# A change to a kernel

A Trainium2 kernel in raw Bass. Each change is traced through the code before it is run; then its result is given, and at the end why.

## The kernel

This version passes the check below. Parts that the changes do not touch are left out, as marked.

~~~python
import math
from contextlib import ExitStack
import numpy as np
import concourse.bass as bass
from concourse import mybir
F32 = mybir.dt.float32
BF16 = mybir.dt.bfloat16
F16 = mybir.dt.float16
I32 = mybir.dt.int32
ALU = mybir.AluOpType
ACT = mybir.ActivationFunctionType
AX = mybir.AxisListType.X
P = 128
# ... lines 14 to 16 left out
LN_EPS = 1e-05
class Sizes:
    def __init__(self, x, dst, Wk, Wa, w_time):
        self.N, self.IN = x.shape
        self.E = dst.shape[0]
        self.T, _, self.PROJ = Wk.shape
        self.TD = w_time.shape[0]
        self.OUT = Wa.shape[1] // 2
        self.H = 4
# ... lines 26 to 31 stand in the diff
        self.NBT = -(-used // (2 * self.B)) * 2
        self.NTT = self.NBT * self.B
        self.CN = self.N // P
        self.CE = self.E // P
        self.REST = self.E - self.CE * P
        self.SG = 16
        self.LN = self.SG // 2
# ... lines 39 to 49 left out
        self.KW = self.PROJ + self.TD
        self.TW = self.KW + self.DK + self.PROJ
# ... lines 52 to 62 left out
def chain(eng, sem, base=0):
    n = [0]
    def link(ins):
        n[0] += 1
        ins.then_inc(sem, 1)
        eng.wait_ge(sem, base + n[0])
    return link, n
def bc(ap, axis, count):
    shape = list(ap.shape)
    shape.insert(axis, count)
    return ap.unsqueeze(axis).broadcast_to(shape)
class Scope:
    held = []
    def __init__(self, nc, ctx, tag):
        self.nc, self.ctx, self.tag = nc, ctx, tag
    def sb(self, name, shape, dt=F32):
        return self.ctx.enter_context(self.nc.sbuf_tensor(f"{self.tag}_{name}", shape, dt))
    def pb(self, name, shape=(P, 512), dt=F32):
        return self.ctx.enter_context(self.nc.psum_tensor(f"{self.tag}_{name}", list(shape), dt))
    def sem(self, name):
        self.held.append(self.nc.alloc_semaphore(f"{self.tag}_{name}"))
        return self.held[-1]
    @classmethod
    def retire(cls, nc):
        nc.clear_and_free_semaphores(cls.held)
        cls.held = []
        nc.all_engine_barrier()
def constants(nc, k, S):
    with ExitStack() as ctx:
        s = Scope(nc, ctx, "const")
        ramp_i = s.sb("ramp_i", [P, P], I32)
        s_pool = s.sem("pool")
        s_dve = s.sem("dve")
        block = ctx.enter_context(nc.Block())
        @block.gpsimd
        def _(pool):
            link, _ = chain(pool, s_pool)
            link(nc.gpsimd.memset(k.ident[:], 0.0))
            link(nc.gpsimd.affine_select(out=k.ident[:], in_=k.ident[:], compare_op=ALU.not_equal, fill=1.0,
                                         base=0, pattern=[[-1, P]], channel_multiplier=1))
            link(nc.gpsimd.iota(ramp_i[:], pattern=[[1, P]], base=0, channel_multiplier=0))
            link(nc.gpsimd.memset(k.ones[:], 1.0))
            link(nc.gpsimd.affine_select(out=k.below[:], in_=k.ones[:], compare_op=ALU.is_gt, fill=0.0,
                                         base=0, pattern=[[1, P]], channel_multiplier=-1))
        @block.vector
        def _(dve):
            link, _ = chain(dve, s_dve)
            dve.wait_ge(s_pool, 3)
# ... lines 111 to 117 stand in the diff
    parts = [(t, min(t + per, T)) for t in range(0, T, per)]
    with ExitStack() as ctx:
        s = Scope(nc, ctx, "group")
        ty = s.sb("ty", [P, NO], I32)
        ids = s.sb("ids", [P, NO], I32)
        none = s.sb("none", [P, NTT], I32)
        one = s.sb("one", [P, T, NO])
# ... lines 125 to 127 left out
        st = s.sb("st", [P, 6, T])
# ... lines 129 to 137 left out
        s_ids, s_ty, s_none, s_in, s_n, s_dve, s_one, s_sum, s_addr, s_scat, s_out = [
            s.sem(n) for n in ("ids", "ty", "none", "in", "n", "dve", "one", "sum", "addr", "scat", "out")]
        block = ctx.enter_context(nc.Block())
        NIN = 16 * ((CN > 0) + (RN > 0))
        @block.sync
        def _(sp):
            sp.wait_ge(s_ty, 1)
            if CN:
                sp.dma_start(ty[:, 0:CN], ntype[0:CN * P].rearrange("(p c) -> p c", p=P)).then_inc(s_in, 16)
            if RN:
                sp.dma_start(ty[0:RN, CN:CN + 1], ntype[CN * P:N].unsqueeze(1)).then_inc(s_in, 16)
            sp.wait_ge(s_none, 1)
            sp.dma_start(slots.rearrange("(p c) o -> p (c o)", p=P), none[:]).then_inc(s_n, 16)
# ... lines 151 to 156 stand in the diff
            if CN:
                nc.gpsimd.iota(ids[:, 0:CN], pattern=[[1, CN]], base=0, channel_multiplier=CN).then_inc(s_ids, 1)
            if RN:
                nc.gpsimd.iota(ids[:, CN:NO], pattern=[[0, 1]], base=CN * P, channel_multiplier=1).then_inc(s_ids, 1)
            pool.wait_ge(s_n, 16)
            pool.wait_ge(s_addr, 1)
            pool.wait_ge(s_ids, (CN > 0) + (RN > 0))
            for c in range(NO):
                nc.gpsimd.indirect_dma_start(slots, bass.IndirectOffsetOnAxis(addr[:, c:c + 1], 0), ids[:, c:c + 1], None,
                                             bounds_check=last_slot, oob_is_err=False).then_inc(s_scat, 16)
            pool.wait_ge(s_scat, 16 * NO)
        @block.tensor
        def _(pe):
            pe.wait_ge(s_one, 1)
            for n, (a, b) in enumerate(parts):
                w = (b - a) * NO
                x = one[:, a:b, :].rearrange("p t c -> p (t c)")
                nc.tensor.matmul(pB[n][:, 0:w], k.below[:], x, start=True, stop=True)
                last = nc.tensor.matmul(pC[n][:, 0:w], k.ones[:], x, start=True, stop=True)
            last.then_inc(s_sum, 1)
        @block.vector
        def _(dve):
            link, _ = chain(dve, s_dve)
            nc.vector.memset(ty[:], T).then_inc(s_ty, 1)
            nc.vector.memset(none[:], N).then_inc(s_none, 1)
# ... lines 182 to 184 left out
            nc.vector.tensor_tensor(one[:], bc(ty[:], 1, T), bc(k.ramp[:, 0:T], 2, NO), ALU.is_equal).then_inc(s_one, 1)
# ... lines 186 to 189 left out
            flat = "p t c -> p (t c)"
# ... lines 191 to 217 left out
def tile_types(nc, k, S, eng, n):
    _, types = nc.values_load_multi_w_load_instructions(
        k.ttype[0:1, bass.ds(n * S.B, S.B)], engines=[eng.engine], min_val=0, max_val=S.T - 1,
        skip_runtime_bounds_check_because="a tile's type")
    return types
def in_turns(eng, count, body):
    if count > 2:
        with eng.Fori(0, count // 2 - 1) as i:
            body(2 * i, 0, i, True)
# ... lines 227 to 266 stand in the diff
            def gather_x(n, h):
                pool.wait_ge(s_idx, n + 1)
                pool.sem_inc(s_turn, 1)
                for j in range(B):
                    nc.gpsimd.indirect_dma_start(xr[h][:, j, :], None, x, bass.IndirectOffsetOnAxis(idx[h][:, j:j + 1], 0),
                                                 bounds_check=last_node, oob_is_err=False).then_inc(s_g[h], 16)
            def body(n, h, turn, more):
                if more:
                    gather_x(n + 1, 1 - h)
                pool.wait_ge(s_kv, n + 1)
                pool.sem_inc(s_turn, 1)
                for j in range(B):
                    nc.gpsimd.indirect_dma_start(table, bass.IndirectOffsetOnAxis(idx[h][:, j:j + 1], 0), kv[h][:, j, :], None,
                                                 bounds_check=last_node, oob_is_err=False).then_inc(s_sc[h], 16)
            nc.gpsimd.memset(xr[1][:], 0.0)
            nc.gpsimd.memset(xr[0][:], 0.0).then_inc(s_clr, 1)
            pool.wait_ge(s_clr, 1)
# ... lines 284 to 286 left out
        def _(dve):
            link, _ = chain(dve, s_dve)
            dve.wait_ge(s_w, 16 * (3 * KC + 3))
# ... lines 290 to 299 left out
            nc.vector.memset(W[:, :, :, PROJ:QO], 0.0).then_inc(s_wq, 1)
        @block.tensor
        def _(pe):
            pe.wait_ge(s_wq, 1)
            def body(n, h, turn, more):
                types = tile_types(nc, k, S, nc.tensor, n)
                pe.wait_ge(s_g[h], 16 * B * (turn + 1))
                pe.wait_ge(s_xTc, 2 * n)
                for j in range(B):
                    for c in range(KC):
                        last = nc.tensor.transpose(pT[j // 2][:, j % 2, c * P:(c + 1) * P], xr[h][:, j, c * P:(c + 1) * P], k.ident[:])
                    if j % 2:
                        last.then_inc(s_xT, 1)
                pe.wait_ge(s_kv, n)
                for j in range(B):
                    if j % 2 == 0:
                        pe.wait_ge(s_xTc, 2 * n + j // 2 + 1)
# ... lines 317 to 320 left out
                    nc.tensor.matmul(pP[j][:, 0:WN], k.ones[0:1, :], bias[:].rearrange("p t n -> p (t n)")[:, bass.ds(types[j] * WN, WN)],
                                     start=False, stop=True).then_inc(s_p, 1)
            in_turns(pe, NBT, body)
        @block.scalar
        def _(act):
            def stage(n, h, turn):
                act.wait_ge(s_sc[h], 16 * B * turn)
                nc.scalar.activation(idx[h][:], k.nodes[:, bass.ds(n * B, B)], ACT.Copy).then_inc(s_idx, 1)
            def body(n, h, turn, more):
# ... lines 330 to 345 left out
        last = nc.vector.tensor_tensor(oh_hi[:, par, d], bc(piece[:, d, 1, bass.ds(col, S.SG)], 1, S.NO), ramp_hi[:], ALU.is_equal)
    return last
def sort_edges(nc, k, S, src, dst, edge_attr, recs, otile1, bys):
    CT, SG, NO = S.CT, S.SG, S.NO
# ... lines 350 to 365 left out
def count_owners(nc, k, S, src, dst, edge_attr, recs, otile1, own, piece, inval, ln, ramp_hi, oh_lo, oh_hi, tri, sel, block4, base):
    CT, CE, REST, SG, NO, NT, NPC = S.CT, S.CE, S.REST, S.SG, S.NO, S.NT, S.NPC
    NG = CT // SG
    LN = S.LN
    TC = -(-NT // 4)
    assert TC <= 512
    with ExitStack() as ctx:
# ... lines 373 to 379 left out
        st = s.sb("st", [P, 5, NO])
# ... lines 381 to 395 left out
        s_in, s_ea, s_dve, s_c, s_oh, s_h, s_hc, s_o, s_oc, s_ot, s_rec, s_pad, s_prep = [
            s.sem(n) for n in ("in", "ea", "dve", "c", "oh", "h", "hc", "o", "oc", "ot", "rec", "pad", "prep")]
        block = ctx.enter_context(nc.Block())
# ... lines 399 to 418 left out
        def _(act):
            act.wait_ge(s_ea, 32 if REST else 16)
            nc.scalar.activation(ln[:], ea[:, :, 0:3], ACT.Ln, bias=1.0)
# ... lines 422 to 526 left out
def place_edges(nc, k, S, recs, bys, own, piece, inval, ln, ramp_hi, oh_lo, oh_hi, tri, sel, block4, base):
    CT, SG, NO, NT, REC, LN = S.CT, S.SG, S.NO, S.NT, S.REC, S.LN
# ... lines 529 to 532 left out
    with ExitStack() as ctx:
# ... lines 534 to 550 left out
        pT = s.pb("pT", [P, LN, P], BF16)
# ... lines 552 to 554 left out
        s_stage, s_oh, s_rowp, s_rows, s_tps, s_tlo, s_l, s_selr, s_addr, s_link, s_turn, s_rec, s_whole = [
            s.sem(n) for n in ("stage", "oh", "rowp", "rows", "tps", "tlo", "l", "selr", "addr", "link", "turn", "rec", "whole")]
        s_b, s_eq, s_cnt, s_cur, s_low = [[s.sem(f"{n}{d}") for d in range(2)] for n in ("b", "eq", "cnt", "cur", "low")]
# ... lines 558 to 561 left out
        block = ctx.enter_context(nc.Block())
        @block.scalar
        def _(act):
            def stage(g, par):
                nc.scalar.activation(own_g[:, par], own[:, :, bass.ds(g * SG, SG)], ACT.Copy)
                nc.scalar.activation(piece_g[:, par, 0:4 * SG].rearrange("p (d a t) -> p d a t", d=2, a=2), piece[:, :, :, bass.ds(g * SG, SG)], ACT.Copy).then_inc(s_stage, 1)
# ... lines 568 to 580 left out
            def body(g, par, i, more):
# ... lines 582 to 603 left out
            def transposes(g, par, u):
                pe.wait_ge(s_oh, g + 1)
                pe.wait_ge(s_tlo, U * g + u)
                for t in range(LN):
                    last = nc.tensor.transpose(pT[:, t, :], oh_lo[:, par, u % 2, :, u // 2 * LN + t], k.ident_b[:])
                last.then_inc(s_tps, 1)
# ... lines 610 to 714 left out
            def body(g, par, i, more):
                pool.wait_ge(s_rec, g + 1)
                pool.wait_ge(s_addr, g + 2)
                pool.sem_inc(s_turn, 1)
                for t in range(SG):
                    nc.gpsimd.indirect_dma_start(recs, bass.IndirectOffsetOnAxis(addr[:, par, 0, t:t + 1], 0),
                                                 rec[:, par, t, :], None, bounds_check=last_slot,
                                                 oob_is_err=False).then_inc(s_scat[par], 16)
                pad(pad_at[:, par, :], s_scat[par])
# ... lines 724 to 727 left out
def angle_table(nc, k, S, s, w_time, b_time, blk):
    G, TD, REC = S.G, S.TD, S.REC
    F3 = 3 * TD
    wb = s.sb("wb", [1, 2 * TD])
    bq = s.sb("bq", [1, F3])
    s_w, s_dve, s_blk = s.sem("w"), s.sem("dve"), s.sem("blk")
    block = s.ctx.enter_context(nc.Block())
# ... lines 735 to 746 left out
    def _(dve):
        link, _ = chain(dve, s_dve)
        link(nc.vector.memset(blk[:], 0.0))
        dve.wait_ge(s_w, 32)
        link(nc.vector.tensor_scalar(wb[:, 0:2 * TD], wb[:, 0:2 * TD], 1.0 / (2 * math.pi), None, ALU.mult))
        nc.vector.tensor_scalar(bq[:].rearrange("p (a b) -> p a b", a=3), bc(wb[:, TD:2 * TD], 1, 3), 0.25, None, ALU.add).then_inc(s_blk, 1)
# ... lines 753 to 756 left out
def exchange(nc, k, S, w_time, b_time, table, recs, spill, mid, runs, bys):
    NT, G, DK, PROJ, TD, H, NO, N, RC, REC = S.NT, S.G, S.DK, S.PROJ, S.TD, S.H, S.NO, S.N, S.RC, S.REC
# ... lines 759 to 766 left out
    RW = TD + S.TW + TD
    RQ = TD + S.KW
    R = 3
    PER = 12
# ... lines 771 to 779 left out
        row = [s.sb(f"row{n}", [P, G, RW]) for n in range(R)]
        kc = [s.sb(f"kc{n}", [P, G, KE]) for n in range(2)]
        pb = [s.sb(f"pb{n}", [P, G, RC]) for n in range(R)]
        rec = [s.sb(f"rec{n}", [P, G, REC]) for n in range(4)]
        at = [s.sb(f"at{n}", [P, G, H + 1]) for n in range(2)]
        of = [s.sb(f"of{n}", [P, G], I32) for n in range(R)]
# ... lines 786 to 791 left out
        pG = [s.pb(f"pG{n}") for n in range(3)]
# ... lines 793 to 796 left out
        (s_tab, s_oh, s_ot, s_otc, s_gat, s_ev, s_own, s_att, s_dve, s_sco, s_clr, s_turn, s_lob, s_of, s_lt, s_ltc, s_sin, s_sinv, s_q) = [
            s.sem(n) for n in ("tab", "oh", "ot", "otc", "gat", "ev", "own", "att", "dve", "sco", "clr", "turn", "lob", "of",
                               "lt", "ltc", "sin", "sinv", "q")]
        s_u, s_tu, s_fr, s_as = [[s.sem(f"{n}{h}") for h in range(2)] for n in ("u", "tu", "fr", "as")]
        s_row, s_v, s_mid, s_fwd = [[s.sem(f"{n}{h}") for h in range(R)] for n in ("row", "v", "mid", "fwd")]
        s_rec = [s.sem(f"rec{h}") for h in range(4)]
        block = ctx.enter_context(nc.Block())
# ... lines 804 to 845 left out
            def gathers(n, i, j):
                q = ring(j, R)
                pool.wait_ge(s_of, n + 1)
                pool.wait_ge(s_v[q], 16 * turn_of(i, j, R, PER))
                pool.sem_inc(s_turn, 1)
                for t in range(G):
                    nc.gpsimd.indirect_dma_start(row[q][:, t, TD:TD + S.TW], None, table,
                                                 bass.IndirectOffsetOnAxis(of[q][:, t:t + 1], 0),
                                                 bounds_check=last_node, oob_is_err=False).then_inc(s_row[q], 16)
# ... lines 855 to 1042 left out
def softmax(nc, k, S, d, att_d, keys, alpha_d, mid=None, bys=None):
# ... lines 1044 to 1046 left out
    with ExitStack() as ctx:
# ... lines 1048 to 1062 left out
        s_in, s_a, s_dve, s_sub, s_exp, s_c, s_t, s_e, s_f, s_k, s_x = [
            s.sem(n) for n in ("in", "a", "dve", "sub", "exp", "c", "t", "e", "f", "k", "x")]
        if bys is not None:
            s_turn = s.sem("turn")
            pb = [s.sb(f"pb{n}", [P, S.LATER, S.RC]) for n in range(8)]
            s_pb, s_sc = [[s.sem(f"{n}{j}") for j in range(8)] for n in ("pb", "sc")]
        block = ctx.enter_context(nc.Block())
# ... lines 1070 to 1072 left out
        def _(sp):
            kv = keys.rearrange("t e -> (t e)")
# ... lines 1075 to 1117 left out
        def _(act):
            if bys is not None:
                for n in range(S.AHEAD):
                    if n >= 8:
                        act.wait_ge(s_sc[n % 8], 16 * S.LATER * (n // 8))
                    nc.scalar.dma_start(pb[n % 8][:], mid[:, n * S.G + S.NOW:(n + 1) * S.G, :]).then_inc(s_pb[n % 8], 16)
            for h in range(H):
                act.wait_ge(s_sub, h + 1)
                nc.scalar.activation(a[:, h, :], a[:, h, :], ACT.Exp, scale=SCALE).then_inc(s_exp, 1)
# ... lines 1127 to 1167 left out
def to_runs(nc, k, S, s, d, crd, keys, att_d, load=None):
    NT, H, NB = S.NT, S.H, S.NB
# ... lines 1170 to 1177 left out
    s_r, s_dve, s_sp, s_key, s_t, s_c, s_kt, s_kc, s_o = [s.sem(n) for n in ("r", "dve", "sp", "key", "t", "c", "kt", "kc", "o")]
    block = s.ctx.enter_context(nc.Block())
# ... lines 1180 to 1205 left out
        link, _ = chain(dve, s_dve)
# ... lines 1207 to 1227 left out
    def _(act):
        for n, bs in enumerate(keyed):
            act.wait_ge(s_kt, n + 1)
            for j, b in enumerate(bs):
                last = nc.scalar.activation(keyT[0:width(b), b, :], pK[n % 2][0:width(b), j, :], ACT.Copy)
            last.then_inc(s_kc, 1)
        for n, bs in enumerate(loads):
            act.wait_ge(s_t, n + 1)
            nc.scalar.activation(attT[:, bs[0]:bs[0] + len(bs), :], pA[n % 2][:, 0:len(bs), :], ACT.Copy).then_inc(s_c, 1)
def weights(nc, k, S, d, alpha_d, al, tiles=None, of=None):
    NB, H = S.NB, S.H
    with ExitStack() as ctx2:
        s2 = Scope(nc, ctx2, f"al{d}")
        alT = s2.sb("alT", [P, NB, P])
        s_i, s_t, s_c, s_o = s2.sem("i"), s2.sem("t"), s2.sem("c"), s2.sem("o")
        pA = [s2.pb(f"pA{n}", [P, 4, P]) for n in range(2)]
        block = ctx2.enter_context(nc.Block())
        loads = [list(range(b, min(b + 4, NB))) for b in range(0, NB, 4)]
        @block.sync
        def _(sp):
            sp.dma_start(alT[:], alpha_d.rearrange("(b t) h e -> (t h) b e", t=32)).then_inc(s_i, 16)
            if tiles is not None:
                sp.dma_start(tiles[:], of).then_inc(s_o, 16)
                sp.wait_ge(s_o, 16)
        @block.tensor
        def _(pe):
            pe.wait_ge(s_i, 16)
            for n, bs in enumerate(loads):
                if n >= 2:
                    pe.wait_ge(s_c, n - 1)
                for j, b in enumerate(bs):
                    last = nc.tensor.transpose(pA[n % 2][:, j, :], alT[:, b, :], k.ident[:])
                last.then_inc(s_t, 1)
        @block.scalar
        def _(act):
            for n, bs in enumerate(loads):
                act.wait_ge(s_t, n + 1)
                nc.scalar.activation(al[:, bs[0] * 32:(bs[-1] + 1) * 32, :].rearrange("p t h -> p (t h)"),
                                     pA[n % 2][:, 0:len(bs), :].rearrange("p b e -> p (b e)"), ACT.Copy).then_inc(s_c, 1)
def aggregate(nc, k, S, s2, d, rows_v, head, al, total, crd=None, mid=None, bys=None):
    NT, G, DK, H, VW, NO = S.NT, S.G, S.DK, S.H, S.VW, S.NO
    NS = NT // G
    AW = VW + H
    HG = G // 2
    row = [s2.sb(f"row{n}", [P, G, AW]) for n in range(4)]
# ... lines 1273 to 1278 left out
    s_w, s_p, s_add, s_oh, s_neg, s_off, s_den, s_al, s_x = [s2.sem(n) for n in ("w", "p", "add", "oh", "neg", "off", "den", "al", "x")]
    block = s2.ctx.enter_context(nc.Block())
# ... lines 1281 to 1283 left out
    if bys is not None:
        pb = [s2.sb(f"pb{n}", [P, S.LATER, S.RC]) for n in range(4)]
        s_pb, s_sc = [[s2.sem(f"{n}{j}") for j in range(4)] for n in ("pb", "sc")]
        s_turn = s2.sem("turn")
# ... lines 1288 to 1300 left out
    def _(pool):
        if bys is not None:
            last_slot = nc.gpsimd.to_reg(P * S.NT - 1)
            with pool.Fori(0, (NS - SKIP) // 4) as i:
                for j in range(4):
                    pool.wait_ge(s_pb[j], 16 * (i + 1))
                    pool.sem_inc(s_turn, 1)
                    for t in range(S.LATER):
                        forward(nc, S, pb[j], t, bys, last_slot).then_inc(s_sc[j], 16)
# ... lines 1310 to 1330 left out
    def _(pe):
        def step(n, j, i, left):
# ... lines 1333 to 1336 left out
            for t in range(G):
# ... lines 1338 to 1341 left out
                if t % 2:
                    last.then_inc(s_p, 1)
        rounds(pe, step)
    @block.scalar
    def _(act):
        def scores_back():
            if bys is not None:
                v = bys.rearrange("(p c) f -> p c f", p=P)
                for j in range(4):
                    act.wait_ge(s_sc[j], 16 * S.LATER * ((NS - SKIP) // 4))
                for a in range(0, NT, NT // 8):
                    nc.scalar.dma_start(crd[:, a:a + NT // 8, :], v[:, a:a + NT // 8, S.SC:S.SC + H + 1]).then_inc(s_x, 16)
        def step(n, j, i, left):
            h = j % 2
            nc.scalar.activation(neg[h][:], k.lo[:, bass.ds(n * G, G)], ACT.Copy, scale=-1.0).then_inc(s_neg, 1)
            nc.scalar.activation(row[j][:, :, VW:AW], al[:, bass.ds(n * G, G), :], ACT.Copy).then_inc(s_al, 1)
# ... lines 1358 to 1362 left out
            act.wait_ge(s_p, n * HG)
            nc.scalar.activation(oh[h][:], off[:], ACT.Relu, bias=1.0, scale=-1.0).then_inc(s_oh, 1)
        rounds(act, step, scores_back)
        if bys is not None:
            act.wait_ge(s_x, 16 * 8)
    @block.vector
    def _(dve):
        nc.vector.memset(den[:], 0.0).then_inc(s_p, HG)
        nc.vector.memset(total[:], 0.0).then_inc(s_add, 2 * HG)
        def weigh(n, j, i):
            dve.wait_ge(s_v[j], 16 * (i + 1))
            r = row[j][:, :, head:head + H * DK].rearrange("p t (h f) -> p t h f", h=H)
            nc.vector.tensor_tensor(r, r, bc(al[:, bass.ds(n * G, G), :], 3, DK), ALU.mult).then_inc(s_w, 1)
        def add(n, j):
# ... lines 1377 to 1379 left out
            for q in range(HG):
                dve.wait_ge(s_p, (n + 1) * HG + q + 1)
# ... lines 1382 to 1391 left out
        link, _ = chain(dve, s_den)
        sums = total[:].rearrange("p (o f) -> p o f", f=AW)
        link(nc.vector.tensor_scalar(den[:], sums[:, :, VW:AW], 1e-16, None, ALU.add))
        link(nc.vector.reciprocal(den[:], den[:]))
        for h in range(H):
            part = sums[:, :, head + h * DK:head + (h + 1) * DK]
            last = nc.vector.tensor_tensor(part, part, bc(den[:, :, h], 2, DK), ALU.mult)
        if d:
            link(last)
            e0 = 0 if head else H * DK
# ... lines 1402 to 1581 stand in the diff
    mid = nc.dram_tensor("mid", [P, S.NT, S.RC], F32, kind="Internal").ap()
    bys = nc.dram_tensor("bys", [P * S.NT, S.RC], F32, kind="Internal").ap()
    runs = nc.dram_tensor("runs", [P, S.NT, S.H + 1], F32, kind="Internal").ap()
    otile1 = nc.dram_tensor("otile1", [1, S.NT], I32, kind="Internal").ap()
    keys = [nc.dram_tensor(f"keys{d}", [S.NT2, P], F32, kind="Internal").ap() for d in range(2)]
    att = [nc.dram_tensor(f"att{d}", [S.NT2, S.H, P], F32, kind="Internal").ap() for d in range(2)]
    alpha = [nc.dram_tensor(f"alpha{d}", [S.NT2, S.H, P], F32, kind="Internal").ap() for d in range(2)]
    with ExitStack() as ctx:
        s = Scope(nc, ctx, "kept")
        k = Kept()
        k.ident = s.sb("ident", [P, P])
        k.ident_b = s.sb("ident_b", [P, P], BF16)
        k.ramp = s.sb("ramp", [P, P])
        k.ones = s.sb("ones", [P, P])
        k.below = s.sb("below", [P, P])
        k.nodes = s.sb("nodes", [P, S.NTT], I32)
# ... lines 1598 to 1605 stand in the diff
            k.otile = [s2.sb("otile0", [1, S.NT], I32)]
            sort_edges(nc, k, S, src, dst, edge_attr_5, recs, otile1, bys)
            Scope.retire(nc)
            exchange(nc, k, S, w_time, b_time, table, recs, spill, mid, runs, bys)
            Scope.retire(nc)
            AW = S.VW + S.H
# ... lines 1612 to 1619 left out
            k.acc0 = s2.sb("acc0", [P, S.NO * AW])
# ... lines 1621 to 1631 left out
            Scope.retire(nc)
            with ExitStack() as ctx3:
                acc1 = Scope(nc, ctx3, "acc1").sb("acc1", [P, S.NO * AW])
                with ExitStack() as ctx4:
                    al = Scope(nc, ctx4, "agg1").sb("al", [P, S.NT2, S.H])
                    k.otile.append(Scope(nc, ctx4, "agg1").sb("otile1", [1, S.NT], I32))
# ... lines 1638 to 1647 stand in the diff
    import concourse.bacc as bacc
    from concourse.bass_utils import run_bass_kernel_spmd
    nc = bacc.Bacc("TRN2", target_bir_lowering=False, num_devices=1)
    arrays, args = {}, []
    for name in _INS:
        a = np.ascontiguousarray(inputs[name])
# ... lines 1654 to 1659 left out
~~~

## The check

Each version is built for the chip and then run in the instruction-level simulator with its race detector on. The run must end, and the outputs must be finite and agree with the reference within bounds. A version can fail by a data race, a semaphore race, a deadlock, NaN or inf, wrong values, a read of memory that it has not written, or a refusal by the build. The simulator fills memory that was never written with NaN and refuses most reads of bytes that still belong to an earlier tile. The race detector takes semaphore waits and drains, with what follows from them, as order. Queue order serves between TensorE's matmuls and transposes, except in the row-tile case below; on another engine it does not order a compute instruction's write after an earlier compute instruction's read, whatever the distance. It also counts as data races, when nothing orders them, two engines on one PSUM bank and 32-partition quadrant, reads included; two matmuls from different row tiles of one tiling mode into one bank and quadrant; and two Pool instructions in which different Q7 cores both read or both write the same 16 partitions, the cores being counted from each operand's start partition. A wait on an engine's compute instruction covers its earlier compute instructions. Most reads of SBUF or PSUM bytes last written under another tensor's name are refused, padding included.

## Change 1, to the kernel above

~~~diff
--- before.py
+++ after.py
@@ -26,6 +26,7 @@
         self.B = 4
         self.DK = (self.PROJ + self.TD) // self.H
         self.KC = self.IN // P
+        self.OC = self.OUT // P
         self.NO = -(-self.N // P)
         self.LAST = self.N - (self.NO - 1) * P
         used = (self.N + self.T * (P - 1)) // P
@@ -111,7 +112,17 @@
             link(nc.vector.tensor_copy(k.ident_b[:], k.ident[:]))
             link(nc.vector.tensor_copy(k.ramp[:], ramp_i[:]))
             link(nc.vector.tensor_copy(k.ramp16[:], bc(k.ramp[:], 2, 16)))
-def group_nodes(nc, k, S, ntype, slots):
+def projection_weights(nc, k, S, w, Wk, bk, Wq, bq, Wv, bv):
+    KO = S.KW + S.DK
+    for c in range(S.KC):
+        r = slice(c * P, (c + 1) * P)
+        nc.scalar.dma_start(w.Wqr[:, c, :, :], Wq[:, r, :].rearrange("t p n -> p t n")).then_inc(w.s_w, 16)
+        nc.scalar.dma_start(w.W[:, c, :, 0:S.PROJ], Wv[:, r, :].rearrange("t p n -> p t n")).then_inc(w.s_w, 16)
+        nc.scalar.dma_start(w.W[:, c, :, KO:S.TW], Wk[:, r, :].rearrange("t p n -> p t n")).then_inc(w.s_w, 16)
+    nc.scalar.dma_start(w.bias[:, :, 0:S.PROJ], bv.unsqueeze(0)).then_inc(w.s_w, 16)
+    nc.scalar.dma_start(w.bias[:, :, KO:S.TW], bk.unsqueeze(0)).then_inc(w.s_w, 16)
+    nc.scalar.dma_start(w.bqr[:], bq.unsqueeze(0)).then_inc(w.s_w, 16)
+def group_nodes(nc, k, S, ntype, slots, w, *params):
     T, NO, CN, NTT, N = S.T, S.NO, S.CN, S.NTT, S.N
     RN = N - CN * P
     per = 512 // NO
@@ -151,6 +162,9 @@
             sp.wait_ge(s_scat, 16 * NO)
             sp.dma_start(k.nodes[:], slots.rearrange("(p c) o -> p (c o)", p=P)).then_inc(s_out, 16)
             sp.wait_ge(s_out, 16)
+        @block.scalar
+        def _(act):
+            projection_weights(nc, k, S, w, *params)
         @block.gpsimd
         def _(pool):
             last_slot = nc.gpsimd.to_reg(P * NTT - 1)
@@ -227,40 +241,31 @@
             body(2 * i + 1, 1, i, True)
     body(count - 2, 0, count // 2 - 1, True)
     body(count - 1, 1, count // 2 - 1, False)
-def project(nc, k, S, x, Wk, bk, Wq, bq, Wv, bv, table):
+def project(nc, k, S, x, w, table, joint):
     H, DK, PROJ, T, KC, B, NBT, N, IN = S.H, S.DK, S.PROJ, S.T, S.KC, S.B, S.NBT, S.N, S.IN
     TAIL = PROJ - (H - 1) * DK
     WN, QO = S.TW, S.KW
     KO = QO + DK
     with ExitStack() as ctx:
         s = Scope(nc, ctx, "proj")
-        W = s.sb("W", [P, KC, T, WN])
-        Wqr = s.sb("Wqr", [P, KC, T, PROJ])
-        bias = s.sb("bias", [1, T, WN])
-        bqr = s.sb("bqr", [1, T, PROJ])
+        W, Wqr, bias, bqr, s_w = w.W, w.Wqr, w.bias, w.bqr, w.s_w
         idx = [s.sb(f"idx{h}", [P, B], I32) for h in range(2)]
         xr = [s.sb(f"xr{h}", [P, B, IN]) for h in range(2)]
         xT = s.sb("xT", [P, B, IN])
         kv = [s.sb(f"kv{h}", [P, B, WN]) for h in range(2)]
         pT = [s.pb(f"pT{n}", [P, 2, IN]) for n in range(2)]
         pP = [s.pb(f"pP{n}") for n in range(B)]
-        s_w, s_wq, s_clr, s_idx, s_xT, s_xTc, s_p, s_kv, s_turn, s_dve = [
-            s.sem(n) for n in ("w", "wq", "clr", "idx", "xT", "xTc", "p", "kv", "turn", "dve")]
+        s_wq, s_clr, s_idx, s_xT, s_xTc, s_p, s_kv, s_turn, s_dve, s_x = [
+            s.sem(n) for n in ("wq", "clr", "idx", "xT", "xTc", "p", "kv", "turn", "dve", "x")]
         s_g = [s.sem(f"g{h}") for h in range(2)]
         s_sc = [s.sem(f"sc{h}") for h in range(2)]
         block = ctx.enter_context(nc.Block())
         @block.sync
         def _(sp):
-            for c in range(KC):
-                r = slice(c * P, (c + 1) * P)
-                sp.dma_start(Wqr[:, c, :, :], Wq[:, r, :].rearrange("t p n -> p t n")).then_inc(s_w, 16)
-                sp.dma_start(W[:, c, :, 0:PROJ], Wv[:, r, :].rearrange("t p n -> p t n")).then_inc(s_w, 16)
-                sp.dma_start(W[:, c, :, KO:WN], Wk[:, r, :].rearrange("t p n -> p t n")).then_inc(s_w, 16)
-            sp.dma_start(bias[:, :, 0:PROJ], bv.unsqueeze(0)).then_inc(s_w, 16)
-            sp.dma_start(bias[:, :, KO:WN], bk.unsqueeze(0)).then_inc(s_w, 16)
-            sp.dma_start(bqr[:], bq.unsqueeze(0)).then_inc(s_w, 16)
+            sp.dma_start(joint[:, S.OUT:], x).then_inc(s_x, 16)
             for h in range(2):
                 sp.wait_ge(s_sc[h], 16 * B * (NBT // 2))
+            sp.wait_ge(s_x, 16)
         @block.gpsimd
         def _(pool):
             last_node = nc.gpsimd.to_reg(N - 1)
@@ -1402,180 +1407,202 @@
             old = k.acc0[:].rearrange("p (o f) -> p o f", f=AW)
             for a, b, w in ((head, k.head0, H * DK), (e0, 0 if k.head0 else H * DK, VW - H * DK)):
                 nc.vector.tensor_tensor(sums[:, :, a:a + w], sums[:, :, a:a + w], old[:, :, b:b + w], ALU.add)
-def store_sums(nc, k, S, total, sums):
-    OUT, NO, N = S.OUT, S.NO, S.N
+def store_sums(nc, k, S, total, joint, W, Wa):
+    OUT, NO, N, OC = S.OUT, S.NO, S.N, S.OC
     AW = S.VW + S.H
     t = total[:].rearrange("p (o f) -> p o f", f=AW)
     with ExitStack() as ctx:
         s = Scope(nc, ctx, "sums")
-        s_o = s.sem("o")
+        W2 = s.sb("W2", [P, OC, S.T, S.IN])
+        s_o, s_w, s_wr = s.sem("o"), s.sem("w"), s.sem("wr")
         block = ctx.enter_context(nc.Block())
         @block.sync
         def _(sp):
             if NO > 1:
-                sp.dma_start(sums[0:(NO - 1) * P, :].rearrange("(o p) f -> p o f", p=P),
+                sp.dma_start(joint[0:(NO - 1) * P, 0:OUT].rearrange("(o p) f -> p o f", p=P),
                              t[:, 0:NO - 1, 0:OUT]).then_inc(s_o, 16)
-            sp.dma_start(sums[(NO - 1) * P:N, :], t[0:S.LAST, NO - 1, 0:OUT]).then_inc(s_o, 16)
+            sp.dma_start(joint[(NO - 1) * P:N, 0:OUT], t[0:S.LAST, NO - 1, 0:OUT]).then_inc(s_o, 16)
             sp.wait_ge(s_o, 32 if NO > 1 else 16)
-def output(nc, k, S, x, sums, Wa, ba, gamma, beta, out):
-    T, OUT, IN, B, NBT, N = S.T, S.OUT, S.IN, S.B, S.NBT, S.N
-    OC = OUT // P
+        @block.scalar
+        def _(act):
+            for c in range(OC):
+                nc.scalar.dma_start(W[:, c], Wa[:, c * P:(c + 1) * P, :].rearrange("t p n -> p t n")).then_inc(s_w, 16)
+                nc.scalar.dma_start(W2[:, c], Wa[:, OUT + c * P:OUT + (c + 1) * P, :].rearrange("t p n -> p t n")).then_inc(s_w, 16)
+        @block.vector
+        def _(dve):
+            dve.wait_ge(s_w, 32 * OC)
+            nc.vector.tensor_tensor(W, W, W2[:], ALU.add).then_inc(s_wr, 1)
+            dve.wait_ge(s_wr, 1)
+def output(nc, k, S, W, joint, ba, gamma, beta, out):
+    T, OUT, IN, B, NBT, N, OC = S.T, S.OUT, S.IN, S.B, S.NBT, S.N, S.OC
+    RB = 3
     with ExitStack() as ctx:
         s = Scope(nc, ctx, "out")
-        W = s.sb("W", [P, OC, T, IN])
-        W2 = s.sb("W2", [P, T, IN])
-        bias = s.sb("bias", [1, T, 3 * IN])
-        idx = [s.sb(f"idx{h}", [P, B], I32) for h in range(2)]
-        xr = [s.sb(f"xr{h}", [P, B, IN]) for h in range(2)]
-        ag = [s.sb(f"ag{h}", [P, B, OUT]) for h in range(2)]
-        z = [s.sb(f"z{h}", [P, B, IN]) for h in range(2)]
-        aT = s.sb("aT", [P, B, OUT])
+        par = s.sb("par", [P, T, 2 * IN])
+        bias = s.sb("bias", [1, T, IN])
+        row = [s.sb(f"row{n}", [P, B, OUT + IN]) for n in range(RB)]
+        aT = [s.sb(f"aT{n}", [P, B, OUT]) for n in range(2)]
         y = s.sb("y", [P, B, IN])
+        u = s.sb("u", [P, B, IN])
+        v = s.sb("v", [P, B, IN])
+        z = [s.sb(f"z{n}", [P, B, IN]) for n in range(2)]
         sq = s.sb("sq", [P, 2, B, IN])
-        st = s.sb("st", [P, 7, B])
-        pT = [s.pb(f"pT{n}", [P, 2, OUT]) for n in range(2)]
-        pP = [s.pb(f"pP{n}", [P, 2, IN]) for n in range(2)]
-        pG = [s.pb(f"pG{n}", [P, 2, IN]) for n in range(B)]
-        s_w, s_w2, s_wr, s_clr, s_idx, s_aT, s_aTc, s_p, s_y, s_gb, s_z, s_link, s_mean, s_sq, s_var, s_root, s_turn = [
-            s.sem(n) for n in ("w", "w2", "wr", "clr", "idx", "aT", "aTc", "p", "y", "gb", "z", "link", "mean", "sq", "var", "root", "turn")]
-        s_g = [s.sem(f"g{h}") for h in range(2)]
+        total = s.sb("total", [P, 2, B])
+        mean = s.sb("mean", [P, 2, B])
+        dev = s.sb("dev", [P, 2, B])
+        var = s.sb("var", [P, 2, B])
+        root = s.sb("root", [P, 2, B])
+        inv = s.sb("inv", [P, 2, B])
+        pT = [[s.pb(f"pT{h}{n}", [P, 2, OUT]) for n in range(2)] for h in range(2)]
+        pP = [[s.pb(f"pP{h}{n}", [P, 2, IN]) for n in range(2)] for h in range(2)]
+        s_par, s_b, s_clr, s_aT, s_aTc, s_p, s_y, s_z, s_link, s_m1, s_m2, s_q1, s_q2, s_var, s_root, s_turn = [
+            s.sem(n) for n in ("par", "b", "clr", "aT", "aTc", "p", "y", "z", "link", "m1", "m2", "q1", "q2", "var", "root", "turn")]
+        s_g = [s.sem(f"g{n}") for n in range(RB)]
         s_sc = [s.sem(f"sc{h}") for h in range(2)]
         block = ctx.enter_context(nc.Block())
         @block.sync
         def _(sp):
-            for c in range(OC):
-                sp.dma_start(W[:, c], Wa[:, c * P:(c + 1) * P, :].rearrange("t p n -> p t n")).then_inc(s_w, 16)
-            for j, b in enumerate((ba, gamma, beta)):
-                sp.dma_start(bias[:, :, j * IN:(j + 1) * IN], b.unsqueeze(0)).then_inc(s_w, 16)
-            for c in range(OC):
-                if c:
-                    sp.wait_ge(s_wr, c)
-                sp.dma_start(W2[:], Wa[:, OUT + c * P:OUT + (c + 1) * P, :].rearrange("t p n -> p t n")).then_inc(s_w2, 16)
+            sp.dma_start(bias[:], ba.unsqueeze(0)).then_inc(s_b, 16)
+            for j, of in enumerate((gamma, beta)):
+                sp.dma_start(par[:, :, j * IN:(j + 1) * IN], bc(of, 0, P)).then_inc(s_par, 16)
             for h in range(2):
-                sp.wait_ge(s_sc[h], 16 * B * (NBT // 2))
+                sp.wait_ge(s_sc[h], 16 * B * ((NBT + 1 - h) // 2))
         @block.gpsimd
         def _(pool):
             last_node = nc.gpsimd.to_reg(N - 1)
-            def gathers(n, h):
-                pool.wait_ge(s_idx, n + 1)
-                pool.sem_inc(s_turn, 1)
+            def gathers(n):
+                if n >= RB:
+                    pool.wait_ge(s_z, n - RB + 1)
+                    pool.sem_inc(s_turn, 1)
                 for j in range(B):
-                    for to, of in ((ag, sums), (xr, x)):
-                        nc.gpsimd.indirect_dma_start(to[h][:, j, :], None, of, bass.IndirectOffsetOnAxis(idx[h][:, j:j + 1], 0),
-                                                     bounds_check=last_node, oob_is_err=False).then_inc(s_g[h], 16)
-            def body(n, h, turn, more):
-                if more:
-                    gathers(n + 1, 1 - h)
+                    nc.gpsimd.indirect_dma_start(row[n % RB][:, j, :], None, joint,
+                                                 bass.IndirectOffsetOnAxis(k.nodes[:, n * B + j:n * B + j + 1], 0),
+                                                 bounds_check=last_node, oob_is_err=False).then_inc(s_g[n % RB], 16)
+            for r in row:
+                nc.gpsimd.memset(r[:], 0.0).then_inc(s_clr, 1)
+            pool.wait_ge(s_clr, RB)
+            pool.sem_inc(s_turn, 1)
+            gathers(0)
+            gathers(1)
+            for n in range(NBT):
+                if n + 2 < NBT:
+                    gathers(n + 2)
                 pool.wait_ge(s_z, n + 1)
                 pool.sem_inc(s_turn, 1)
                 for j in range(B):
-                    nc.gpsimd.indirect_dma_start(out, bass.IndirectOffsetOnAxis(idx[h][:, j:j + 1], 0), z[h][:, j, :], None,
-                                                 bounds_check=last_node, oob_is_err=False).then_inc(s_sc[h], 16)
-            for b in (*xr, *ag):
-                last = nc.gpsimd.memset(b[:], 0.0)
-            last.then_inc(s_clr, 1)
-            pool.wait_ge(s_clr, 1)
-            gathers(0, 0)
-            in_turns(pool, NBT, body)
+                    nc.gpsimd.indirect_dma_start(out, bass.IndirectOffsetOnAxis(k.nodes[:, n * B + j:n * B + j + 1], 0), z[n % 2][:, j, :], None,
+                                                 bounds_check=last_node, oob_is_err=False).then_inc(s_sc[n % 2], 16)
         @block.tensor
         def _(pe):
-            pe.wait_ge(s_wr, OC)
-            def body(n, h, turn, more):
-                types = tile_types(nc, k, S, nc.tensor, n)
-                pe.wait_ge(s_g[h], 32 * B * (turn + 1))
-                pe.wait_ge(s_aTc, 2 * n)
+            flat = bias[:].rearrange("p t n -> p (t n)")
+            def transposes(n):
+                h = n % 2
+                pe.wait_ge(s_g[n % RB], 16 * B * (n // RB + 1))
+                if n >= 2:
+                    pe.wait_ge(s_aTc, 2 * (n - 1))
                 for j in range(B):
                     for c in range(OC):
-                        last = nc.tensor.transpose(pT[j // 2][:, j % 2, c * P:(c + 1) * P], ag[h][:, j, c * P:(c + 1) * P], k.ident[:])
+                        last = nc.tensor.transpose(pT[h][j // 2][:, j % 2, c * P:(c + 1) * P], row[n % RB][:, j, c * P:(c + 1) * P], k.ident[:])
                     if j % 2:
                         last.then_inc(s_aT, 1)
-                flat = bias[:].rearrange("p t n -> p (t n)")
-                pe.wait_ge(s_y, n)
+            transposes(0)
+            pe.wait_ge(s_b, 16)
+            for n in range(NBT):
+                h = n % 2
+                if n + 1 < NBT:
+                    transposes(n + 1)
+                types = tile_types(nc, k, S, nc.tensor, n)
+                if n >= 2:
+                    pe.wait_ge(s_y, n - 1)
                 for j in range(B):
                     if j % 2 == 0:
                         pe.wait_ge(s_aTc, 2 * n + j // 2 + 1)
                     for c in range(OC):
-                        nc.tensor.matmul(pP[j // 2][:, j % 2, :], aT[:, j, c * P:(c + 1) * P],
-                                         W[:].rearrange("p c t n -> p c (t n)")[:, c, bass.ds(types[j] * IN, IN)],
+                        nc.tensor.matmul(pP[h][j // 2][:, j % 2, :], aT[h][:, j, c * P:(c + 1) * P],
+                                         W.rearrange("p c t n -> p c (t n)")[:, c, bass.ds(types[j] * IN, IN)],
                                          start=(c == 0), stop=False)
-                    nc.tensor.matmul(pP[j // 2][:, j % 2, :], k.ones[0:1, :], flat[:, bass.ds(types[j] * (3 * IN), IN)],
+                    nc.tensor.matmul(pP[h][j // 2][:, j % 2, :], k.ones[0:1, :], flat[:, bass.ds(types[j] * IN, IN)],
                                      start=False, stop=True).then_inc(s_p, 1)
-                pe.wait_ge(s_gb, n)
-                for j in range(B):
-                    nc.tensor.matmul(pG[j][:].rearrange("p a n -> p (a n)"), k.ones[0:1, :],
-                                     flat[:, bass.ds(types[j] * (3 * IN) + IN, 2 * IN)], start=True, stop=True).then_inc(s_p, 1)
-            in_turns(pe, NBT, body)
         @block.scalar
         def _(act):
-            def stage(n, h, turn):
-                act.wait_ge(s_sc[h], 16 * B * turn)
-                nc.scalar.activation(idx[h][:], k.nodes[:, bass.ds(n * B, B)], ACT.Copy).then_inc(s_idx, 1)
-            def body(n, h, turn, more):
-                if more:
-                    stage(n + 1, 1 - h, turn + h)
+            def turned(n):
                 for j in range(2):
                     act.wait_ge(s_aT, 2 * n + j + 1)
-                    act.wait_ge(s_p, n * 2 * B)
-                    nc.scalar.activation(aT[:, 2 * j:2 * j + 2, :], pT[j][:], ACT.Copy).then_inc(s_aTc, 1)
-                for r in range(2):
-                    act.wait_ge(s_mean, 2 * n + r + 1)
+                    if n >= 2:
+                        act.wait_ge(s_p, (n - 1) * B)
+                    nc.scalar.activation(aT[n % 2][:, 2 * j:2 * j + 2, :], pT[n % 2][j][:], ACT.Copy).then_inc(s_aTc, 1)
+            turned(0)
+            for m in range(NBT + 1):
+                if m + 1 < NBT:
+                    turned(m + 1)
+                if m:
+                    act.wait_ge(s_m2, m)
                     for j in range(B):
-                        last = nc.scalar.activation(sq[:, r, j, :], y[:, j, :], ACT.Square, bias=st[:, 1, j:j + 1],
-                                                    accum_out=st[:, 2, j:j + 1])
-                    last.then_inc(s_sq, 1)
-                    act.wait_ge(s_var, 2 * n + r + 1)
-                    nc.scalar.activation(st[:, 4, :], st[:, 3, :], ACT.Sqrt).then_inc(s_root, 1)
-            stage(0, 0, 0)
-            in_turns(act, NBT, body)
+                        last = nc.scalar.activation(sq[:, 1, j, :], v[:, j, :], ACT.Square, bias=mean[:, 1, j:j + 1],
+                                                    accum_out=dev[:, 1, j:j + 1])
+                    last.then_inc(s_q2, 1)
+                if m < NBT:
+                    act.wait_ge(s_m1, m + 1)
+                    for j in range(B):
+                        last = nc.scalar.activation(sq[:, 0, j, :], y[:, j, :], ACT.Square, bias=mean[:, 0, j:j + 1],
+                                                    accum_out=dev[:, 0, j:j + 1])
+                    last.then_inc(s_q1, 1)
+                act.wait_ge(s_var, m + 1)
+                nc.scalar.activation(root[:], var[:], ACT.Sqrt).then_inc(s_root, 1)
         @block.vector
         def _(dve):
-            dve.wait_ge(s_w, 16 * (OC + 3))
-            for c in range(OC):
-                dve.wait_ge(s_w2, 16 * (c + 1))
-                nc.vector.tensor_tensor(W[:, c], W[:, c], W2[:], ALU.add).then_inc(s_wr, 1)
-            PER = 7
-            def body(n, h, turn, more):
-                link, n_link = chain(dve, s_link, n * PER)
-                def normalise(to, r, sem):
-                    link(nc.vector.tensor_reduce(st[:, 0, :], y[:], op=ALU.add, axis=AX))
-                    nc.vector.tensor_scalar(st[:, 1, :], st[:, 0, :], -1.0 / IN, None, ALU.mult).then_inc(s_mean, 1)
-                    dve.wait_ge(s_sq, 2 * n + r + 1)
-                    nc.vector.tensor_scalar(st[:, 3, :], st[:, 2, :], 1.0 / IN, LN_EPS, ALU.mult, ALU.add).then_inc(s_var, 1)
-                    dve.wait_ge(s_root, 2 * n + r + 1)
-                    link(nc.vector.reciprocal(st[:, 5, :], st[:, 4, :]))
+            link, _ = chain(dve, s_link)
+            flat = par[:].rearrange("p t n -> p (t n)")
+            nc.vector.memset(dev[:], 0.0)
+            link(nc.vector.memset(mean[:], 0.0))
+            for m in range(NBT + 1):
+                n = m - 1
+                if n >= 0:
+                    nc.vector.tensor_scalar(mean[:, 1, :], total[:, 1, :], -1.0 / IN, None, ALU.mult).then_inc(s_m2, 1)
+                if m < NBT:
+                    types = tile_types(nc, k, S, nc.vector, m)
+                    x = row[m % RB][:, :, OUT:OUT + IN]
                     for j in range(B):
-                        last = nc.vector.tensor_scalar(to[:, j, :], y[:, j, :], st[:, 1, j:j + 1], st[:, 5, j:j + 1], ALU.add, ALU.mult)
-                    if sem is None:
-                        link(last)
-                    else:
-                        last.then_inc(sem, 1)
-                for j in range(2):
-                    dve.wait_ge(s_p, n * 2 * B + 2 * j + 2)
-                    last = nc.vector.tensor_tensor(y[:, 2 * j:2 * j + 2, :], xr[h][:, 2 * j:2 * j + 2, :], pP[j][:], ALU.add)
-                last.then_inc(s_y, 1)
-                dve.wait_ge(s_y, n + 1)
-                normalise(y, 0, None)
-                dve.wait_ge(s_p, (n + 1) * 2 * B)
-                for j in range(B):
-                    last = nc.vector.tensor_tensor(y[:, j, :], y[:, j, :], pG[j][:, 0, :], ALU.mult)
-                link(last)
-                for j in range(B):
-                    last = nc.vector.tensor_tensor(y[:, j, :], y[:, j, :], pG[j][:, 1, :], ALU.add)
-                last.then_inc(s_gb, 1)
-                dve.wait_ge(s_gb, n + 1)
-                link(nc.vector.tensor_tensor(y[:], y[:], xr[h][:], ALU.add))
-                dve.wait_ge(s_sc[h], 16 * B * turn)
-                normalise(z[h], 1, s_z)
-                dve.wait_ge(s_z, n + 1)
-                assert n_link[0] == PER, n_link
-            in_turns(dve, NBT, body)
+                        dve.wait_ge(s_p, m * B + j // 2 * 2 + 2)
+                        last = nc.vector.scalar_tensor_tensor(out=y[:, j, :], in0=x[:, j, :], scalar=1.0, in1=pP[m % 2][j // 2][:, j % 2, :],
+                                                              op0=ALU.mult, op1=ALU.add, accum_out=total[:, 0, j:j + 1])
+                    last.then_inc(s_y, 1)
+                    dve.wait_ge(s_y, m + 1)
+                    nc.vector.tensor_scalar(mean[:, 0, :], total[:, 0, :], -1.0 / IN, None, ALU.mult).then_inc(s_m1, 1)
+                    if m == 0:
+                        dve.wait_ge(s_par, 32)
+                    for j in range(B):
+                        nc.vector.tensor_tensor(x[:, j, :], x[:, j, :], flat[:, bass.ds(types[j] * (2 * IN) + IN, IN)], ALU.add)
+                    dve.wait_ge(s_m1, m + 1)
+                    for j in range(B):
+                        last = nc.vector.scalar_tensor_tensor(out=u[:, j, :], in0=y[:, j, :], scalar=mean[:, 0, j:j + 1],
+                                                              in1=flat[:, bass.ds(types[j] * (2 * IN), IN)], op0=ALU.add, op1=ALU.mult)
+                    link(last)
+                    dve.wait_ge(s_q1, m + 1)
+                if n >= 0:
+                    dve.wait_ge(s_q2, n + 1)
+                nc.vector.tensor_scalar(var[:], dev[:], 1.0 / IN, LN_EPS, ALU.mult, ALU.add).then_inc(s_var, 1)
+                dve.wait_ge(s_root, m + 1)
+                link(nc.vector.reciprocal(inv[:], root[:]))
+                if n >= 0:
+                    if n >= 2:
+                        dve.wait_ge(s_sc[n % 2], 16 * B * (n // 2))
+                    for j in range(B):
+                        last = nc.vector.tensor_scalar(z[n % 2][:, j, :], v[:, j, :], mean[:, 1, j:j + 1], inv[:, 1, j:j + 1], ALU.add, ALU.mult)
+                    last.then_inc(s_z, 1)
+                    dve.wait_ge(s_z, n + 1)
+                if m < NBT:
+                    for j in range(B):
+                        last = nc.vector.scalar_tensor_tensor(out=v[:, j, :], in0=u[:, j, :], scalar=inv[:, 0, j:j + 1], in1=x[:, j, :],
+                                                              op0=ALU.mult, op1=ALU.add, accum_out=total[:, 1, j:j + 1])
+                    link(last)
 class Kept:
     pass
 def gnn_resnorm(nc, x, src, dst, edge_attr_5, node_type_19, Wk, bk, Wq, bq, Wv, bv, Wa, ba, gamma, beta, w_time, b_time, out):
     Scope.held = []
     S = Sizes(x, dst, Wk, Wa, w_time)
     slots = nc.dram_tensor("slots", [P * S.NTT, 1], I32, kind="Internal").ap()
-    sums = nc.dram_tensor("sums", [S.N, S.OUT], F32, kind="Internal").ap()
+    joint = nc.dram_tensor("joint", [S.N, S.OUT + S.IN], F32, kind="Internal").ap()
     table = nc.dram_tensor("table", [S.N, S.TW], F32, kind="Internal").ap()
     recs = nc.dram_tensor("recs", [P * S.NT, S.REC], F32, kind="Internal").ap()
     spill = nc.dram_tensor("spill", [P, S.NT, S.VW], F32, kind="Internal").ap()
@@ -1598,8 +1625,16 @@
         k.ttype = s.sb("ttype", [1, S.NTT], I32)
         k.ramp16 = s.sb("ramp16", [P, P, S.SG], BF16)
         constants(nc, k, S)
-        group_nodes(nc, k, S, node_type_19, slots)
-        project(nc, k, S, x, Wk, bk, Wq, bq, Wv, bv, table)
+        with ExitStack() as ctx1:
+            s1 = Scope(nc, ctx1, "weights")
+            w = Kept()
+            w.W = s1.sb("W", [P, S.KC, S.T, S.TW])
+            w.Wqr = s1.sb("Wqr", [P, S.KC, S.T, S.PROJ])
+            w.bias = s1.sb("bias", [1, S.T, S.TW])
+            w.bqr = s1.sb("bqr", [1, S.T, S.PROJ])
+            w.s_w = s1.sem("w")
+            group_nodes(nc, k, S, node_type_19, slots, w, Wk, bk, Wq, bq, Wv, bv)
+            project(nc, k, S, x, w, table, joint)
         Scope.retire(nc)
         with ExitStack() as ctx2:
             s2 = Scope(nc, ctx2, "edge")
@@ -1638,10 +1673,12 @@
                     weights(nc, k, S, 1, alpha[1], al, k.otile[1], otile1)
                     with ExitStack() as ctx5:
                         aggregate(nc, k, S, Scope(nc, ctx5, "sum1"), 1, bys_v, 0, al, acc1)
-                store_sums(nc, k, S, acc1, sums)
+                Scope.retire(nc)
+                W = k.acc0[:, 0:S.OC * S.T * S.IN].rearrange("p (c t n) -> p c t n", c=S.OC, t=S.T)
+                store_sums(nc, k, S, acc1, joint, W, Wa)
             Scope.retire(nc)
-        output(nc, k, S, x, sums, Wa, ba, gamma, beta, out)
-        Scope.retire(nc)
+            output(nc, k, S, W, joint, ba, gamma, beta, out)
+            Scope.retire(nc)
 _INS = ["x", "src", "dst", "edge_attr_5", "node_type_19", "L0_gnn_Wk", "L0_gnn_bk", "L0_gnn_Wq", "L0_gnn_bq", "L0_gnn_Wv",
         "L0_gnn_bv", "L0_gnn_Wa", "L0_gnn_ba", "L0_gnn_gamma", "L0_gnn_beta", "L0_gnn_w_time", "L0_gnn_b_time"]
 def kernel(**inputs):
~~~

### Trace

1. Hunks in order.
- Sizes gains OC = OUT // P.
- `projection_weights` issues the projection loads on the scalar queue, inside `group_nodes`, counted on w.s_w.
- `project` takes the tensors from w, drops its own loads, and copies x into joint[:, OUT:] on s_x.
- `store_sums` writes joint[:, 0:OUT] and forms W (a view of k.acc0) as Wa upper plus Wa lower, using W2.
- `output` is rewritten: rings of three rows, two aT, two z, eight PSUM tensors, static loops, and a vector loop skewed by one tile.
- The caller adds the weights scope and one Scope.retire, and moves output inside ctx2.

2. Early weight loads. There are three DMAs per c for KC values of c, then three more, each adding 16: 16*(3*KC+3). The vector engine in project still has `dve.wait_ge(s_w, 16 * (3 * KC + 3))`. PE starts after s_wq, which comes from the vector engine. KO = KW + DK equals project's KO, so KO:TW has width PROJ as before. The tensors belong to ctx1, open across both functions, so names and bytes match. The semaphore is cleared only by the retire after project, when the full count has been awaited. The `w = (b - a) * NO` in the tensor body is local to that body. Whether lines 125 to 137 rebind w at function level cannot be seen.

3. joint. Do the two halves together cover what output gathers? x is [N, IN] and goes to columns OUT: with `sp.wait_ge(s_x, 16)`. Rows 0 to (NO-1)*P and the rest go to 0:OUT, awaited through s_o. A gather reads a row of OUT+IN floats into row[..][:, j, :] of that width. All DRAM bytes are written before output's block.

4. W over acc0. Its last readers are the vector adds of `old` in aggregate d=1. That block ends and Scope.retire puts an all-engine barrier before the DMAs into W. All of W is written under acc0's name, then `dve.wait_ge(s_w, 32 * OC)` matches two DMAs per c. The in-place add is awaited on s_wr. acc0 is an s2 tensor, and output now lies inside ctx2, so it stays allocated. Whether NO*AW reaches OC*T*IN rests on sizes not printed. A short slice would fail. The extra retire also needs every aggregate and weights count to be settled; the printed DMA counts are awaited, and the left-out ones cannot be checked.

5. PSUM. pT is 2 by 2 and pP is 2 by 2, one bank each since the old [P, 2, OUT] and [P, 2, IN] fitted: eight banks. The matmul groups for j=0 and j=1 share a bank but run one after the other. The second start clears bits, not data, and the first group is already closed.

6. PE and scalar by hand.
- transposes(0) waits s_g[0] >= 64 and gives s_aT 1, 2. At n=0, transposes(1) gives 3, 4, then the matmuls wait s_aTc 1, 2 and give s_p 1 to 4.
- At n=1, transposes(2) waits s_aTc >= 2: pT[0] has been read.
- At n=2, transposes(3) waits s_g[0] >= 128 and s_aTc >= 4; the matmuls wait s_y >= 1, so pP[0] has been read.
- Scalar turned(2) waits s_p >= 4, so aT[0] is free.
- The vector read of pP waits m*4+2 for j=0,1 and m*4+4 for j=2,3, so no bank is read while PE still fills it.

7. Could this circle? transposes(3) needs gathers(3), which needs s_z >= 1, from vector m=1. That needs s_p 8 (PE n=1, already past), s_q1 2, s_q2 1 and s_root 2, all from scalar m=1. Scalar m=1 first runs turned(2), which needs transposes(2), issued at PE n=1 with gathers(2) issued before Pool's first s_z wait. Scalar asks for turned(3) only at m=2. A middle n shifts all by one. At m=NBT, scalar has no turned and no q1; it does q2, then waits s_var NBT+1, which vector gives. Sync waits 64*(NBT/2) for both h. The chain closes.

8. Row ring. gathers(n) waits s_z >= n-2, that is z of tile n-3. z of tile k is issued in iteration k+1, after the linked v of iteration k, the last reader of its x columns. PE's transposes of that tile precede its s_p. The in-place beta add touches only OUT:OUT+IN, disjoint from the transposed columns, and follows `dve.wait_ge(s_y, m + 1)`. Skipped rows (index N) hold memset zeros or old finite values with beta added again, and are never scattered. All three memsets are awaited with s_clr >= 3.

9. Vector hazards.
- y is rewritten at m+1 after s_q1 and the linked u.
- v is rewritten after s_q2 and the awaited s_z.
- mean[:, 0] is awaited on s_m1 before u. mean[:, 1] is read by z after s_q2, which scalar gives only after s_m2.
- dev half 1 is written at scalar m after scalar has seen s_m2 m, later than vector's previous var read. At m=0 half 1 is the memset zero, so Sqrt sees LN_EPS.
- root is overwritten only after s_var m+1, which follows the linked reciprocal.
- z[n%2] at n=2 waits s_sc[0] >= 64, scatter 0; only one round is ever in flight per semaphore.
- sq and dev rewrites by scalar follow its wait on s_var, behind vector's waits on q1 and q2.

10. Arithmetic. y = x*1 + pP; u = (y - mean)*gamma; v = u*inv0 + (x + beta); z = (v - mean1)*inv1. Algebraically that is the old computation: normalise, gamma, beta, add x, normalise. inv[:, 1] in iteration m belongs to tile m-1, as z needs. par holds gamma then beta, and offsets types*2*IN and +IN agree.

11. Legality. Each scalar_tensor_tensor has at most one PSUM input, and every SBUF operand starts at partition 0. k.nodes columns are static offsets. Vector loads tile types from k.ttype, written long before. The Trainium skill does not say how many registers unrolled loads may hold, nor how accum_out combines on this instruction; a plain overwriting sum is what the code needs.

12. Nothing found breaks. The riskiest new access is the in-place beta add on a row shared with gathers and transposes, closed by `pool.wait_ge(s_z, n - RB + 1)` and the s_y wait. The remaining risk lies in space, register use and acc0's size. The forecast is a pass.

Verdict before the run: it passes the check (chance of passing: 75 in 100).

### Result

The version passed the check. It also gave the right result on a Trainium2 chip.

## Why change 1 passed

A near version failed with a data race:

~~~text
PsumBankConflict: PSUM bank conflict (core 0): DVE READ(out_pP00) and the earlier PE WRITE(out_pP00) both use PSUM bank 4, partitions 0-31, and nothing orders them: the earlier instruction is PE instruction #26153 and engine DVE is only synchronized with PE instructions through #26151.
Prior Instruction I-12911 :  PE Matmult out=[dt.float32@out_pP00_set+256:[[512, 128], [1, 256]]] in=[dt.float32@edge_acc0_set:R[PE_tmp_12909][[12740, 128], [1, 256]], dt.float32@out_aT0_set+384:[[1024, 128], [1, 128]]] start_tensor_calc=False stop_tensor_calc=False tile_size=(128, 128) tile_position=(0, 0) 
[cut]
~~~

From that version to this one:

~~~diff
--- before.py
+++ after.py
@@ -1564,5 +1564,5 @@
                     x = row[m % RB][:, :, OUT:OUT + IN]
                     for j in range(B):
-                        dve.wait_ge(s_p, m * B + j + 1)
+                        dve.wait_ge(s_p, m * B + j // 2 * 2 + 2)
                         last = nc.vector.scalar_tensor_tensor(out=y[:, j, :], in0=x[:, j, :], scalar=1.0, in1=pP[m % 2][j // 2][:, j % 2, :],
                                                               op0=ALU.mult, op1=ALU.add, accum_out=total[:, 0, j:j + 1])
~~~

The tightest place is the vector read of `pP` while PE is still working on the same bank. `pP[h][j // 2]` holds two tiles' results in one bank, so j=0 and j=1 share it, and so do j=2 and j=3. `dve.wait_ge(s_p, m * B + j // 2 * 2 + 2)` waits for 2 increments before reading j=0 or 1, and for 4 before j=2 or 3, at m=0. PE has then finished both halves of the bank. Its next matmuls into that bank, two steps of `n` later, wait on `s_y`.

The near version waited `m * B + j + 1`, so j=0 was read after one increment. The message shows this. The PE write goes to `out_pP00_set+256`, the j=1 half, from `out_aT0_set+384`, which is j=1, c=1 (256 + 128). It is instruction #26153, while DVE is synchronized only through #26151, which is likely the bias matmul of j=0. The columns differ, yet bank 4, partitions 0-31 is shared.

The deciding rule is that two engines on one bank and quadrant must be ordered even at disjoint columns. It comes from the stated check and the message, and the Trainium skill's PSUM page describes it as a hardware error. The near version on a chip: not run.

The trace in hindsight. The forecast was right. Step 6 decided it: the waits of `m*4+2` for j=0,1 and `m*4+4` for j=2,3 keep reads off a bank that PE still fills, and step 5 had counted the shared banks correctly as eight. Steps 2, 4 and 11 rested partly on left-out lines or unknowns: a possible rebinding of `w`, whether acc0 is long enough, other semaphore counts, registers, and `accum_out`. The pass settles these for this program; the message also prints an acc0 row of 12740 elements. Step 12 ranked the in-place beta add as riskiest, while the near run broke at the `pP` read.

To carry over. When a change packs two matmul results into one PSUM bank and quadrant and another engine reads them one at a time, check that the wait before the first read covers every PE write there that does not itself wait for that read, not only the columns being read.
